# A change to a kernel

A Trainium2 kernel in raw Bass. Each change is traced through the code before it is run; then its result is given, and at the end why.

## The inputs

From the reference program:

~~~python
kernel_name = 'mk_perceiver_d4_seqx_r4_9edc8f'
~~~

The reference program's inputs, by name, type and shape:

~~~text
x: float32 [64, 32, 256]
ctx_1024: float32 [64, 257, 256]
fside_1x1xSxS2_0: float32 [1, 1, 32, 257]
mask_BxS2_ik0: int32 [64, 257]
mask_Bx1x1xS2_bf1: bool [64, 1, 1, 257]
L0_xattn_Wq_c: float32 [256, 256]
L0_xattn_bq_c: float32 [256]
L0_xattn_Wk_s: float32 [256, 256]
L0_xattn_bk_s: float32 [256]
L0_xattn_Wv_s: float32 [256, 256]
L0_xattn_bv_s: float32 [256]
L0_xattn_Wq_s: float32 [256, 256]
L0_xattn_bq_s: float32 [256]
L0_xattn_Wk_c: float32 [256, 256]
L0_xattn_bk_c: float32 [256]
L0_xattn_Wv_c: float32 [256, 256]
L0_xattn_bv_c: float32 [256]
L0_xattn_Wg: float32 [256, 512]
L0_xattn_bg: float32 [256]
L0_attn_w_q: float32 [256, 256]
L0_attn_w_k: float32 [256, 256]
L0_attn_w_v: float32 [256, 256]
L0_attn_w_o: float32 [256, 256]
L0_attn_b_o: float32 [256]
L0_ffn_ln_scale: float32 [256]
L0_ffn_ln_bias: float32 [256]
L0_ffn_attn_w: float32 [256, 256]
L0_ffn_attn_b: float32 [256]
L0_ffn_gate_w: float32 [8, 256]
L0_ffn_w1: float32 [8, 256, 1024]
L0_ffn_b1: float32 [8, 1024]
L0_ffn_w2: float32 [8, 1024, 256]
L0_ffn_b2: float32 [8, 256]
L0_ffn_next_w: float32 [256, 256]
L0_ffn_next_b: float32 [256]
L1_xattn_Wq: float32 [256, 256]
L1_xattn_bq: float32 [256]
L1_xattn_Wk: float32 [256, 256]
L1_xattn_bk: float32 [256]
L1_xattn_Wv: float32 [256, 256]
L1_xattn_bv: float32 [256]
L1_xattn_Wo: float32 [256, 256]
L1_xattn_bo: float32 [256]
L1_attn_Wq: float32 [512, 256]
L1_attn_bq: float32 [512]
L1_attn_Wk: float32 [512, 256]
L1_attn_bk: float32 [512]
L1_attn_Wv: float32 [512, 256]
L1_attn_bv: float32 [512]
L1_attn_Wo: float32 [256, 512]
L1_attn_bo: float32 [256]
L1_ffn_gamma: float32 [256]
L1_ffn_beta: float32 [256]
L1_ffn_w_q: float32 [2048, 256]
L1_ffn_keys: float32 [8, 64, 2, 128]
L1_ffn_key_in: float32 [4096, 256]
L1_ffn_key_out: float32 [4096, 256]
L2_xattn_Wq: float32 [256, 256]
L2_xattn_bq: float32 [256]
L2_xattn_Wk: float32 [256, 256]
L2_xattn_bk: float32 [256]
L2_xattn_Wv: float32 [256, 256]
L2_xattn_bv: float32 [256]
L2_xattn_Wo: float32 [256, 256]
L2_xattn_bo: float32 [256]
L2_attn_q_w: float32 [256, 256]
L2_attn_q_b: float32 [256]
L2_attn_k_w: float32 [256, 256]
L2_attn_k_b: float32 [256]
L2_attn_v_w: float32 [256, 256]
L2_attn_v_b: float32 [256]
L2_attn_o_w: float32 [256, 256]
L2_attn_o_b: float32 [256]
L2_ffn_router_w: float32 [8, 256]
L2_ffn_experts_bias: float32 [8]
L2_ffn_w1: float32 [8, 256, 512]
L2_ffn_w3: float32 [8, 256, 512]
L2_ffn_w2: float32 [8, 512, 256]
L2_ffn_sw1: float32 [1, 256, 512]
L2_ffn_sw3: float32 [1, 256, 512]
L2_ffn_sw2: float32 [1, 512, 256]
L3_xattn_Wq: float32 [256, 16, 16]
L3_xattn_Wk: float32 [256, 16, 16]
L3_xattn_Wv: float32 [256, 16, 16]
L3_xattn_Wo: float32 [16, 16, 256]
L3_attn_W_kqv: float32 [256, 768]
L3_attn_b_kqv: float32 [768]
L3_attn_W_proj: float32 [256, 256]
L3_attn_b_proj: float32 [256]
L3_attn_slopes: float32 [16]
L3_ffn_router_w: float32 [8, 256]
L3_ffn_router_bias: float32 [8]
L3_ffn_sw1: float32 [256, 512]
L3_ffn_sw3: float32 [256, 512]
L3_ffn_sw2: float32 [512, 256]
L3_ffn_ew1: float32 [8, 256, 256]
L3_ffn_ew2: float32 [8, 256, 256]
~~~

## The kernel

This version passes the check below. Parts that the changes do not touch are left out, as marked.

~~~python
from contextlib import ExitStack
import numpy as np
import concourse.bass as bass
from concourse import mybir
from concourse.alu_op_type import AluOpType as ALU
ACT = mybir.ActivationFunctionType
F32 = mybir.dt.float32
BF16 = mybir.dt.bfloat16
I32 = mybir.dt.int32
U8 = mybir.dt.uint8
U32 = mybir.dt.uint32
X = mybir.AxisListType.X
P = 128
D = 256
C = D // P
B = 64
S = 32
KEYS = 257
T = B * S
NT = T // P
BT = P // S
# ... lines 22 to 62 left out
    where, at = {}, 0
# ... lines 64 to 66 left out
    table = np.concatenate([np.asarray(a, np.float32) for a in parts.values()], axis=1)
    return np.ascontiguousarray(table), where, np.stack([lo, hi], axis=1).reshape(-1)
class Core:
    def __init__(self, nc, inputs, x_sb, const, where, packs):
# ... lines 71 to 73 left out
        self.number, self.group, self.arenas = None, (), ()
# ... lines 75 to 81 stand in the diff
        return self.const[0:rows, at:at + n]
    def rows(self, name, n=P):
# ... lines 84 to 103 left out
def semaphores(nc, tag, names):
    return {n: nc.alloc_semaphore(f"{tag}_{n}") for n in names.split()}
# ... lines 106 to 108 left out
    engine.nop(nofuse=True)
# ... lines 110 to 114 left out
def after(engine, sem, count, alone=False):
    if isinstance(count, int) and count < 1:
        return
    if alone:
        wait(engine, sem, count)
    else:
        engine.wait_ge(sem, count)
def staged_tiles(engine, turn, count=NT, first=1):
# ... lines 123 to 142 left out
def self_attention(core, tag, rope=False, alibi=False):
    nc = core.nc
    R, HH = 4, 2
    HE = HD + 1
    QA = 2 if rope else 1
    XA = QA + 1
    with ExitStack() as ctx:
        def sb(name, shape, dt=F32):
            return ctx.enter_context(nc.sbuf_tensor(f"{tag}_{name}", shape, dt))
# ... lines 152 to 158 left out
        wt = {k: pack[k] for k in "qkvo"}
# ... lines 160 to 167 left out
        probsT = sb("probsT", [P, R, BT, S])
# ... lines 169 to 180 left out
        ps_o = ps("ps_o", [P, 512])[:, 0:R * 4 * HE].rearrange("p (r g e) -> p r g e", r=R, g=4)
# ... lines 182 to 189 left out
        ident = core.table("ident")
# ... lines 191 to 201 left out
        def there(i, k):
            return not isinstance(i, int) or 0 <= i + k < NT
# ... lines 204 to 235 left out
        def _(pe):
# ... lines 237 to 251 left out
            def turn_rows(i):
# ... lines 253 to 261 left out
                if there(i, -1):
                    after(pe, s["ctxT_ready"], i - 1)
                    rows = mixed[:].rearrange("p r g d -> p (r g d)")
# ... lines 265 to 288 left out
            def values(n, slot):
# ... lines 290 to 293 left out
                for b in range(BT):
                    for c in range(C):
                        by_head = wt["v"][:, c, :].rearrange("p (a r h d) -> p a h r d", a=C, r=R, h=HH)
                        for g in range(4):
                            at = slice(32 * g, 32 * g + 32)
                            last = nc.tensor.matmul(ps_v[at, b, :], xnT[:, slot, c, S * b:S * b + S],
                                                    by_head[:, g // HH, g % HH], start=(c == 0), stop=(c == C - 1),
                                                    skip_group_check=True, tile_position=(0, 32 * g))
# ... lines 302 to 403 left out
        def _(dve):
# ... lines 405 to 420 left out
            def norm_context(n):
                dve.wait_ge(s["o_ready"], n)
                nc.vector.reciprocal(rinv[:], ps_o[:, :, :, HD]).then_inc(s["inv_ready"], 1)
# ... lines 424 to 487 left out
def cross_attention(core, tag, mask=None, mask_type=None):
    nc = core.nc
    K2 = KEYS - 1
    R, HH = 4, 2
    with ExitStack() as ctx:
        def sb(name, shape, dt=F32):
            return ctx.enter_context(nc.sbuf_tensor(f"{tag}_{name}", shape, dt))
# ... lines 495 to 506 stand in the diff
        rows = {k: pack[k] for k in ("bv", "bo") if k in pack}
        ctx_tail = pack["ctx_tail"]
        ctx_sb = sb("ctx_sb", [P, BT, C, K2])
        stats, mean, rstd = sb("stats", [P, 6]), sb("mean", [P, 2]), sb("rstd", [P, 1])
# ... lines 511 to 518 stand in the diff
        bias = sb("bias", [P, BT, KEYS]) if mask else pack["bias"]
        mask_raw = sb("mask_raw", [P, BT, KEYS], mask_type) if mask else None
# ... lines 521 to 527 stand in the diff
        x_plus_bo = sb("x_plus_bo", [P, D])
        ps_s = ps("ps_s", [P, R, 512])
# ... lines 530 to 538 stand in the diff
        first_values = (halves(ps_s[:, 1]), halves(ps_s[:, 3]), halves(ps_p[:].rearrange("p r k -> p (r k)")))
        ps_p2 = ps_kv[:].rearrange("p a (r k) -> p (a r) k", r=2)
        def is_draining(t, last):
            return last and t >= 1
        ident = core.table("ident")
        block = ctx.enter_context(nc.Block())
        @block.sync
        def _(sp):
# ... lines 547 to 549 left out
            def load_mask(i):
                sp.dma_start(mask_raw[:].rearrange("p b k -> p (b k)"),
                             mask_rows[bass.ds(i, 1), :].broadcast_to([P, BT * KEYS])).then_inc(s["mask_loaded"], 16)
# ... lines 553 to 568 left out
        def all_tiles(engine, turn):
            turn(0, first=True, last=False)
            with engine.Fori(1, NT - 1) as i:
                turn(i, first=False, last=False)
            turn(NT - 1, first=False, last=True)
        def batch(t, n, first, last):
            if (t < 0 and first) or (t >= BT and last):
# ... lines 576 to 578 left out
        def _(pool):
            def put_tail_keys(i, n):
# ... lines 581 to 600 stand in the diff
                                        ALU.mult).then_inc(per_batch["share_ready"][b], 1)
            def turn(i, first, last):
                n = i + 1
                for t in range(BT):
                    ahead, before = (batch(t + k, n, first, last) for k in (1, -1))
                    if t == 0:
                        if "bo" in rows:
                            after(pool, s["x_done"], n - 1)
                            nc.gpsimd.tensor_tensor(x_plus_bo[:], core.x[:, i, :], rows["bo"][:], ALU.add).then_inc(
                                s["x_biased"], 1)
                        if not last:
                            layer_norm_root(pool, nc, s, n + 1, mean[:], rstd[:], core.table("minus_half"))
# ... lines 613 to 640 stand in the diff
            def turn_xn(n):
                after(pe, s["x_done"], n - 2)
                pe.wait_ge(s["xn_ready"], n)
                nc.tensor.transpose(ps_q[:, 0:P], xn[:, 0:P], ident)
                nc.tensor.transpose(ps_q[:, P:D], xn[:, P:D], ident).then_inc(s["xn_turned"], 1)
            def queries(n):
                pe.wait_ge(s["xnT_ready"], n)
                for oc in range(C):
                    for c in range(C):
                        last = nc.tensor.matmul(ps_q[:, oc * P:oc * P + P], wt["q"][:, c, oc * P:oc * P + P],
                                                xnT[:, c, :], start=(c == 0), stop=(c == C - 1))
                last.then_inc(s["q_ready"], 1)
            def tail_projections():
                for oc in range(C):
                    for c in range(C):
# ... lines 656 to 664 stand in the diff
                pe.wait_ge(per_batch["ctx_loaded"][b], n * 16)
                if before:
                    pe.wait_ge(per_batch["v_kept"][before[0]], before[1])
                for oc in range(C):
                    for c in range(C):
                        last = nc.tensor.matmul(dst[:, oc, :], wt["k"][:, c, oc * P:oc * P + P],
# ... lines 671 to 681 left out
            def score(at, before):
                b, n = at
                if before:
                    pe.wait_ge(per_batch["biased_ready"][before[0]], before[1])
                pe.wait_ge(s["q_spread"], n)
                pe.wait_ge(s["tail_put"], n)
# ... lines 688 to 695 left out
            def turn_probs_1(at, before, draining):
                b, n = at
                if before:
                    pe.wait_ge(per_batch["probsT_1" if draining else "probsT_2"][before[0]], before[1])
# ... lines 700 to 703 left out
            def turn_probs_2(at, before, draining):
                b, n = at
                if draining:
                    pe.wait_ge(per_batch["v_kept"][BT - 1], n)
                    pe.wait_ge(per_batch["probsT_2"][before[0]], before[1])
                else:
                    pe.wait_ge(per_batch["probsT_1"][b], n)
                for r in range(R):
                    last = nc.tensor.transpose((ps_p2 if draining else ps_p)[:, r, :], scores[:, b, r, P:K2], ident)
                last.then_inc(per_batch["probs_turned_2"][b], 1)
# ... lines 714 to 729 stand in the diff
                    for kc in range(2):
                        for r in range(R):
# ... lines 732 to 738 stand in the diff
                pe.wait_ge(per_batch["oT_kept"][BT - 1], n)
# ... lines 740 to 744 left out
            def turn(i, first, last):
                n = i + 1
                for t in range(BT):
                    now, before, ahead, ahead2, ahead3 = (batch(t + k, n, first, last) for k in (0, -1, 1, 2, 3))
                    if first and t == 0:
                        pe.wait_ge(per_batch["v_kept"][2], 1)
                    turn_probs_1(now, before, is_draining(t - 1, last))
# ... lines 752 to 757 left out
                    turn_probs_2(now, before, is_draining(t, last))
# ... lines 759 to 771 left out
            keys((1, 1), None, first_keys[1])
            queries(1)
            values((1, 1), first_values[1])
            keys((2, 1), None, first_keys[2])
            pe.wait_ge(s["tail_values"], 1)
            values((2, 1), first_values[2])
            for b in range(2):
                pe.wait_ge(per_batch["kT_ready"][b], 1)
                pe.wait_ge(per_batch["v_kept"][b], 1)
# ... lines 781 to 785 left out
        def _(act):
            def keep_xnT(n):
                act.wait_ge(s["xn_turned"], n)
                nc.scalar.copy(xnT[:].rearrange("p c n -> p (c n)"), ps_q).then_inc(s["xnT_ready"], 1)
            def keep_q(n):
                act.wait_ge(s["q_ready"], n)
                after(act, s["q_spread"], n - 1)
                for c in range(C):
# ... lines 794 to 796 left out
                    else:
                        last = nc.scalar.copy(qT[:, c, :], ps_q[:, c * P:c * P + P])
                last.then_inc(s["qT_ready"], 1)
            def keep_tail_keys():
                act.wait_ge(s["tail_keys_ready"], 1)
                for c in range(C):
                    if "bk" in cols:
                        last = nc.scalar.activation(k_tail[:, c, :], ps_kt[:, c * B:c * B + B], ACT.Identity,
                                                    bias=cols["bk"][:, c:c + 1])
# ... lines 806 to 811 stand in the diff
                after(act, per_batch["scores_ready"][b], n - 1)
                for c in range(C):
# ... lines 814 to 816 left out
                    else:
                        last = nc.scalar.copy(kT[:, b, c, 0:K2], src[:, c, :])
                last.then_inc(per_batch["kT_ready"][b], 1)
            def exps(at, pairs):
# ... lines 821 to 825 left out
                if r == R - 1:
                    last.then_inc(per_batch["exp_ready"][b], 1)
            def keep_probs(at, before2):
                b, n = at
                act.wait_ge(per_batch["probs_turned_1"][b], n)
                if before2:
                    act.wait_ge(per_batch["o_ready"][before2[0]], before2[1])
                nc.scalar.copy(probsT[:, b % 2, 0], ps_p[:]).then_inc(per_batch["probsT_1"][b], 1)
            def keep_shares(at, before2):
                b, n = at
# ... lines 836 to 842 stand in the diff
                    now, before2, ahead, ahead3 = (batch(t + k, n, first, last) for k in (0, -2, 1, 3))
                    keep_probs(now, before2)
# ... lines 845 to 852 left out
                    keep_shares(now, before2)
                    if ahead:
# ... lines 855 to 860 stand in the diff
            keep_q(1)
            keep_keys((2, 1), first_keys[2])
            exps((0, 1), range(R))
            all_tiles(act, turn)
        @block.vector
        def _(dve):
# ... lines 867 to 871 left out
            def spread_q(n):
                dve.wait_ge(s["qT_ready"], n)
                after(dve, per_batch["scores_ready"][BT - 1], n - 1)
                for c in range(C):
                    last = nc.vector.tensor_tensor(
                        q_by_half[:, c], qT[:, c, :].rearrange("p (b q) -> p b q", b=BT).unsqueeze(2).broadcast_to(
                            [P, BT, HH, S]),
# ... lines 879 to 890 stand in the diff
                    dve.wait_ge(s["mask_bias_ready"], n)
                after(dve, per_batch["probs_turned_2"][b], n - 1)
                after(dve, per_batch["tail_share_ready"][b], n - 1)
                wait(dve, per_batch["scores_ready"][b], n)
                for r in range(R):
# ... lines 896 to 907 left out
                    last = nc.vector.tensor_tensor(v[:, b], src[:], rows["bv"][:].unsqueeze(1).broadcast_to(
                        [P, 2, D]), ALU.add)
# ... lines 910 to 912 left out
            def keep_probs(at, before2, draining):
                b, n = at
                dve.wait_ge(per_batch["probs_turned_2"][b], n)
                if before2:
                    dve.wait_ge(per_batch["o_ready"][before2[0]], before2[1])
                nc.vector.tensor_copy(probsT[:, b % 2, 1], ps_p2 if draining else ps_p[:]).then_inc(per_batch["probsT_2"][b], 1)
# ... lines 919 to 923 left out
            def weigh(at, before):
                b, n = at
# ... lines 926 to 933 stand in the diff
                dve.wait_ge(per_batch["o_weighed"][b], n)
                nc.vector.tensor_tensor(oT[:, :, b, :], weighed[:, :, 0, :], weighed[:, :, 1, :], ALU.add).then_inc(
                    per_batch["oT_kept"][b], 1)
            def add_output(i, n):
                dve.wait_ge(s["y_ready"], n)
                if "bo" in rows:
# ... lines 940 to 943 left out
            def turn(i, first, last):
                n = i + 1
                for t in range(BT):
                    now, before, before2, ahead, ahead2, ahead3 = (batch(t + k, n, first, last)
# ... lines 948 to 954 left out
                    keep_probs(now, before2, is_draining(t, last))
# ... lines 956 to 961 left out
                    weigh(now, before)
                    if not last and t == 0:
                        tile_normed(i + 1, n + 1)
# ... lines 965 to 971 stand in the diff
                keep_values((b, 1), first_values[b])
# ... lines 973 to 977 left out
def complex_attention(core, tag):
# ... lines 979 to 983 left out
    with ExitStack() as ctx:
        def sb(name, shape, dt=F32):
            return ctx.enter_context(nc.sbuf_tensor(f"{tag}_{name}", shape, dt))
# ... lines 987 to 994 left out
        bq, bk, bv, bo = (pack["b" + k] for k in "qkvo")
# ... lines 996 to 1005 left out
        probs, probsT = sb("probs", [P, S]), sb("probsT", [P, S])
# ... lines 1007 to 1013 left out
        ident = core.table("ident")
# ... lines 1015 to 1024 left out
        def there(i, k):
            return not isinstance(i, int) or 0 <= i + k < NT
# ... lines 1027 to 1057 left out
        def _(pe):
# ... lines 1059 to 1100 left out
            def scores(n, slot):
                after(pe, s["exp_ready"], n - 1)
                pe.wait_ge(s["tT_ready"], n)
                nc.tensor.matmul(ps_s, core.table("ones")[0:1, :], bias_product[:], start=True, stop=False,
                                 skip_group_check=True)
                for c in range(C):
                    for b, at in batches():
                        nc.tensor.matmul(ps_s[at, :], xnT[:, slot, c, at], w[:, c, :], start=False, stop=False,
                                         skip_group_check=True, tile_position=(0, S * b))
# ... lines 1110 to 1141 left out
        def _(act):
            def keep_products():
                act.wait_ge(s["m_ready"], 1)
                nc.scalar.copy(m[:], ps_m[:]).then_inc(s["m_kept"], 1)
            def keep_xnT(n, slot):
                after(act, s["scores_ready"], n - 2)
                act.wait_ge(s["xn_turned"], n)
                nc.scalar.copy(xnT[:, slot].rearrange("p c n -> p (c n)"), ps_t).then_inc(s["xnT_ready"], 1)
# ... lines 1150 to 1160 left out
            def keep_z(n, slot):
                after(act, s["y_ready"], n - 2)
                act.wait_ge(s["z_ready"], n)
                nc.scalar.copy(z[:, slot, :], ps_z).then_inc(s["z_kept"], 1)
# ... lines 1165 to 1179 left out
        def _(dve):
            def spread_bv():
                nc.vector.tensor_copy(bv_rows[:], bv.unsqueeze(2).broadcast_to([P, CE, P])).then_inc(s["bv_spread"], 1)
# ... lines 1183 to 1197 left out
            def turn_probs(n):
                dve.wait_ge(s["exp_ready"], n)
                after(dve, s["y_ready"], n - 1)
                nc.vector.transpose(probsT[:], probs[:]).then_inc(s["probs_turned"], 1)
# ... lines 1202 to 1209 left out
            def next_norm(i, n):
                wait(dve, s["x_done"], n)
                nc.vector.bn_stats(next_stats[:], core.x[:, i, :]).then_inc(s["next_stats_ready"], 1)
                after(dve, s["next_rstd_ready"], n - 1, alone=True)
                wait(dve, s["next_stats_ready"], n)
                nc.vector.bn_aggr(next_moments[:], next_stats[:]).then_inc(s["next_mean_ready"], 1)
# ... lines 1216 to 1227 stand in the diff
                if is_turn(i, -AHEAD):
# ... lines 1229 to 1237 left out
            next_norm(NT - 1, NT)
SEL = 2 * S
def gated_cross_attention(core, tag):
# ... lines 1241 to 1243 left out
    with ExitStack() as ctx:
        def sb(name, shape, dt=F32):
            return ctx.enter_context(nc.sbuf_tensor(f"{tag}_{name}", shape, dt))
# ... lines 1247 to 1254 left out
        wt = core.pack(tag)
        wg = wt["Wg"]
        cols = {k: wt[k] for k in ("bq_c", "bk_c", "bk_s", "bq_s", "bv_s_col")}
        rows = {k: wt[k] for k in ("bv_c", "bv_s", "bg")}
# ... lines 1259 to 1283 left out
        ident, ones = core.table("ident"), core.table("ones")
# ... lines 1285 to 1675 left out
def fixed_experts_ffn(core, tag):
    nc = core.nc
    E, HID = 8, 4 * D
    HC = HID // P
    U = NT // E
    N = U * P
    w = "L0_ffn_"
    with ExitStack() as ctx:
        def sb(name, shape, dt=F32):
            return ctx.enter_context(nc.sbuf_tensor(f"{tag}_{name}", shape, dt))
        def ps(name, shape):
            return ctx.enter_context(nc.psum_tensor(f"{tag}_{name}", shape, F32))
        s = semaphores(nc, tag, """w1_loaded w2_loaded w1_used w2_used ps_t_used flatT_ready
# ... lines 1689 to 1693 left out
        h_ready = [nc.alloc_semaphore(f"{tag}_h_ready{k}") for k in range(HC // 2)]
        h_kept = [nc.alloc_semaphore(f"{tag}_h_kept{k}") for k in range(HC // 2)]
# ... lines 1696 to 1698 left out
        w1, w2 = sb("w1", [P, C, HID]), sb("w2", [P, HC, D])
# ... lines 1700 to 1703 left out
        hT = sb("hT", [P, HC, N])
# ... lines 1705 to 1708 left out
        ps_e, ps_y = ps("ps_e", [P, C, N]), ps("ps_y", [P, U, D])
        ident = core.table("ident")
        block = ctx.enter_context(nc.Block())
        @block.sync
        def _(sp):
# ... lines 1714 to 1716 left out
            with sp.Fori(0, E) as e:
# ... lines 1718 to 1721 left out
                sp.dma_start(w2[:], w2_by_expert[e]).then_inc(s["w2_loaded"], 16)
                sp.dma_start(b2[:], core.inputs[w + "b2_col"][e]).then_inc(s["w2_loaded"], 16)
# ... lines 1724 to 1733 left out
        def _(pe):
# ... lines 1735 to 1747 left out
            def projection(n):
                after(pe, s["xaT_ready"], n - 1)
                pe.wait_ge(half_read[U - 1], n)
                for oc in range(C):
                    for c in range(C):
                        last = nc.tensor.matmul(ps_a[:, oc, :], attn_w[:, c, oc * P:oc * P + P], xn2T[:, c, :],
                                                start=(c == 0), stop=(c == C - 1))
                last.then_inc(s["attn_ready"], 1)
            def first_layer(n):
                pe.wait_ge(s["w1_loaded"], n * 32)
                pe.wait_ge(s["xaT_ready"], n)
                for k in range(HC // 2):
                    after(pe, h_kept[k], n - 1)
                    for hc in (2 * k, 2 * k + 1):
                        for c in range(C):
# ... lines 1763 to 1778 stand in the diff
                for u in range(U):
# ... lines 1780 to 1783 left out
            def turn(e, now, ahead, ahead2):
# ... lines 1785 to 1787 left out
                    first_layer(e + 1)
# ... lines 1789 to 1797 stand in the diff
            staged_tiles(pe, turn, E)
        @block.scalar
        def _(act):
# ... lines 1801 to 1803 left out
            def keep_turned(n, u):
                after(act, s["xaT_ready"], n - 1)
                act.wait_ge(turned[u], n)
                for c in range(C):
                    last = nc.scalar.copy(flatT[:, c, u * P:u * P + P], ps_t[:, c, :])
                last.then_inc(flat_read[u], 1)
                for c in range(C):
                    last = nc.scalar.activation(xn2T[:, c, u * P:u * P + P], ps_t[:, C + c, :], ACT.Identity,
                                                bias=cols["ln_bias"][:, c:c + 1], scale=cols["ln_scale"][:, c:c + 1])
                last.then_inc(half_read[u], 1)
            def gelus(n):
                after(act, s["out_ready"], n - 1)
                for k in range(HC // 2):
# ... lines 1817 to 1822 left out
                    last.then_inc(h_kept[k], 1)
                act.wait_ge(h_kept[HC // 2 - 1], n)
                act.sem_inc(s["w1_used"], 1)
            def keep_expert_output(n):
                after(act, s["y_ready"], n - 1)
                act.wait_ge(s["out_ready"], n)
                act.wait_ge(s["w2_loaded"], n * 32)
                for c in range(C):
                    last = nc.scalar.activation(eoT[:, c, :], ps_e[:, c, :], ACT.Identity, bias=b2[:, c:c + 1])
                last.then_inc(s["eoT_ready"], 1)
                act.wait_ge(s["eoT_ready"], n)
                act.sem_inc(s["w2_used"], 1)
            def turn(e, now, ahead, ahead2):
                if now:
# ... lines 1837 to 1847 stand in the diff
        @block.vector
# ... lines 1849 to 1904 left out
def normed_features(core, tag, xnT_all, router=None, prefetch=None):
    nc = core.nc
    E = 8
    with ExitStack() as ctx:
        def sb(name, shape, dt=F32):
            return ctx.enter_context(nc.sbuf_tensor(f"{tag}_{name}", shape, dt))
# ... lines 1911 to 1917 left out
        if router:
            weights, bias_row, kind, gates = router
# ... lines 1920 to 1925 left out
            weigh, share = sb("weigh", [P, NT, 2]), sb("share", [P, NT, 2])
# ... lines 1927 to 1931 left out
        ident = core.table("ident")
        block = ctx.enter_context(nc.Block())
        @block.sync
        def _(sp):
            if router:
                sp.dma_start(rw[:], core.inputs[weights]).then_inc(s["weights_loaded"], 16)
                sp.dma_start(rb[:], core.rows(bias_row)).then_inc(s["weights_loaded"], 16)
# ... lines 1939 to 2061 left out
        self.count, self.hidden, self.swiglu, self.ups = count, hidden, swiglu, 2 if swiglu else 1
# ... lines 2063 to 2072 left out
def sorted_experts_ffn(core, tag, router, routed, shared, trailing, out=None):
# ... lines 2074 to 2076 left out
    RING = 4
    GT = 4
    NG = NT // GT
    weights_name, bias_name, kind = router
    order = ([("shared", i) for i in range(NT - trailing)] + [("routed", b) for b in range(RB)]
             + [("shared", i) for i in range(NT - trailing, NT)])
    N = len(order)
# ... lines 2084 to 2086 left out
    with ExitStack() as ctx:
        def sb(name, shape, dt=F32):
            return ctx.enter_context(nc.sbuf_tensor(f"{tag}_{name}", shape, dt))
# ... lines 2090 to 2126 left out
        weigh, share = sb("weigh", [P, NT, 2]), sb("share", [P, NT, 2])
# ... lines 2128 to 2147 left out
        ident = core.table("ident")
# ... lines 2149 to 2218 left out
        def _(pe):
# ... lines 2220 to 2236 left out
                nc.tensor.matmul(ps_r[:, at], core.table("earlier"),
                                 chosen_in[:, tiles(g), :].rearrange("p t e -> p (t e)"), start=True, stop=False)
                last = nc.tensor.matmul(ps_r[:, at], core.table("ones"),
                                        earlier_in[:, tiles(g), :].rearrange("p t e -> p (t e)"), start=False, stop=True)
                if g == NG - 1:
                    last = nc.tensor.matmul(ps_r[:, COUNTS], core.table("ones"), earlier_in[:, NT, :], start=True,
                                            stop=True)
                last.then_inc(s["ranked"], 1)
            def turn_rows(n):
                which, i = order[n]
                if which == "routed":
                    pe.wait_ge(rows_loaded[i % RING], 16 * (i // RING + 1))
                    rows = xs[:, i % RING, :]
# ... lines 2250 to 2427 left out
                step(nc.vector.tensor_tensor_scan(ends[:], core.table("ones")[:, 0:E], blocks[:], 0.0, ALU.mult,
                                                  ALU.add), "block_ends")
# ... lines 2430 to 2467 left out
            def shares():
                if kind == "softmax":
                    dve.wait_ge(then["exps"], 1)
                step(nc.vector.tensor_tensor(total[:], weigh[:, :, 0], weigh[:, :, 1], ALU.add), "total")
                if kind == "sigmoid":
                    step(nc.vector.tensor_scalar(enough[:], total[:], 1e-9, None, ALU.is_gt), "enough")
                    step(nc.vector.tensor_scalar(total[:], total[:], 1e-9, None, ALU.add), "total_plus")
                step(nc.vector.reciprocal(total[:], total[:]), "inverse")
                step(nc.vector.tensor_tensor(share[:], weigh[:], total[:].unsqueeze(2).broadcast_to([P, NT, 2]),
                                             ALU.mult), "share")
                if kind == "sigmoid":
                    step(nc.vector.tensor_scalar(share[:], share[:], 0.5, None, ALU.subtract), "shifted")
                    step(nc.vector.tensor_tensor(share[:], share[:], enough[:].unsqueeze(2).broadcast_to([P, NT, 2]),
                                                 ALU.mult), "masked")
                    step(nc.vector.tensor_scalar(share[:], share[:], 0.5, None, ALU.add), "shared")
# ... lines 2483 to 2569 left out
EN = PH * K8
# ... lines 2571 to 2586 left out
        def sb(name, shape, dt=F32):
            return ctx.enter_context(nc.sbuf_tensor(f"{tag}_{name}", shape, dt))
# ... lines 2589 to 2601 left out
        ident = core.table("ident")
# ... lines 2603 to 2669 left out
def chosen_units(core, tag, xnT_all, folded, norm_scale, norm_bias, key_in, key_out, units_loaded):
    nc = core.nc
    J = NK // 2
    K = 8
    TC = NK // K
# ... lines 2675 to 2677 left out
        def sb(name, shape, dt=F32):
            return ctx.enter_context(nc.sbuf_tensor(f"{tag}_{name}", shape, dt))
# ... lines 2680 to 2689 left out
        first = sb("first", [P, 2, TC, P], BF16)
# ... lines 2691 to 2707 left out
        ps_p = ps("ps_p", [P, 2, 512])[:, :, 0:TC * J].rearrange("p h (j n) -> p h j n", j=J)
# ... lines 2709 to 2711 left out
        ps_e = ps("ps_e", [P, 4, P])
        ident = core.table("ident")
# ... lines 2714 to 2793 left out
                pe.wait_ge(s["weighed"], tile * K + (k + 3))
# ... lines 2795 to 2834 left out
                    after(act, s["weighed"], tile * K + (2 - K))
# ... lines 2836 to 2861 left out
            dve.sem_inc(s["weighed"], 2)
# ... lines 2863 to 3008 left out
        at, arrays, where[tag] = 0, [], {}
        for key, kind, name in items:
# ... lines 3011 to 3041 left out
        core = Core(nc, inputs, x_sb, const, where, packs)
        core.next_mean = ctx.enter_context(nc.sbuf_tensor("next_mean", [P, NT, 1], F32))
        core.next_rstd = ctx.enter_context(nc.sbuf_tensor("next_rstd", [P, NT, 1], F32))
# ... lines 3045 to 3087 left out
    table, where, rows = constant_tables()
# ... lines 3089 to 3150 left out
        for key, kind, name in items:
# ... lines 3152 to 3168 left out
~~~

## The check

Each version is built for the chip and then run in the instruction-level simulator with its race detector on. The run must end, and the outputs must be finite and agree with the reference within bounds. A version can fail by a data race, a semaphore race, a deadlock, NaN or inf, wrong values, a read of memory that it has not written, or a refusal by the build. The simulator fills memory that was never written with NaN and refuses most reads of bytes that still belong to an earlier tile. The race detector takes semaphore waits and drains, with what follows from them, as order. Queue order serves between TensorE's matmuls and transposes, except in the row-tile case below; on another engine it does not order a compute instruction's write after an earlier compute instruction's read, whatever the distance. It also counts as data races, when nothing orders them, two engines on one PSUM bank and 32-partition quadrant, reads included; two matmuls from different row tiles of one tiling mode into one bank and quadrant; and two Pool instructions in which different Q7 cores both read or both write the same 16 partitions, the cores being counted from each operand's start partition. A wait on an engine's compute instruction covers its earlier compute instructions. Most reads of SBUF or PSUM bytes last written under another tensor's name are refused, padding included.

## Change 1, to the kernel above

~~~diff
--- before.py
+++ after.py
@@ -75,7 +75,6 @@
         self.rows_flat = nc.dram_tensor("rows_by_expert", (REGION_BLOCKS * P, ROW), F32, kind="Internal").ap()
         self.rows_by_expert = self.rows_flat.rearrange("(b p) d -> b p d", p=P)
         self.y_by_choice = nc.dram_tensor("y_by_choice", (DUMP + ROUTED_BLOCKS * P, D), F32, kind="Internal").ap()
-        self.tail_values = nc.dram_tensor("tail_values", (B, D), F32, kind="Internal").ap()
         self.rows_cleared = nc.alloc_semaphore("rows_cleared")
     def table(self, name, rows=P):
         at, n = self.where[name]
@@ -495,12 +494,12 @@
         def ps(name, shape):
             return ctx.enter_context(nc.psum_tensor(f"{tag}_{name}", shape, F32))
         s = semaphores(nc, tag, LN_SEMS + """ xn_turned xnT_ready q_ready qT_ready q_spread
-            tail_keys_ready tail_keys tail_values_ready tail_values tail_stored first_tails rest_of_tails tail_put
+            tail_keys_ready tail_keys tail_values_ready tail_values tail_put tail_values_put
             y_ready x_biased x_done mask_loaded mask_bias_ready""")
         per_batch = {k: [nc.alloc_semaphore(f"{tag}_{k}{b}") for b in range(BT)] for k in
                      """ctx_loaded k_ready kT_ready v_ready v_kept scores_ready biased_ready max_ready
                      exp_ready inv_ready share_ready tail_share_ready probs_turned_1 probs_turned_2 probsT_1 probsT_2
-                     shares_turned shares_kept o_ready o_weighed oT_kept""".split()}
+                     shares_turned shares_kept o_ready o_with_last o_weighed oT_kept""".split()}
         pack = core.pack(tag)
         wt, wo = {k: pack[k] for k in "qkv"}, pack["o"]
         cols = {k: pack[k] for k in ("bq", "bk") if k in pack}
@@ -511,8 +510,7 @@
         xn, xnT, qT = sb("xn", [P, D]), sb("xnT", [P, C, P]), sb("qT", [P, C, P])
         q_by_half = sb("q_by_half", [P, C, BT, HH, S])
         k_tail = sb("k_tail", [P, C, B])
-        v_tail = sb("v_tail", [B, D])
-        tails = sb("tails", [P, NT, BT, P])
+        v_tail, v_last = sb("v_tail", [P, C, B]), sb("v_last", [P, C, BT])
         kT = sb("kT", [P, BT, C, KEYS])
         v = sb("v", [P, BT, 2, D])
         scores = sb("scores", [P, BT, R, KEYS])
@@ -521,7 +519,7 @@
         minus_big, rsum, rinv = sb("minus_big", [P, BT, R]), sb("rsum", [P, BT, R]), sb("rinv", [P, BT, R])
         big = sb("big", [P, BT, R])
         share, tail_share = sb("share", [P, 2, R, 32]), sb("tail_share", [P, 2, R, 32])
-        shareT = sb("shareT", [P, 2, P])
+        shareT, lastT = sb("shareT", [P, 2, 2, P]), sb("lastT", [P, P])
         probsT = sb("probsT", [P, 2, 2, R, P])
         weighed = sb("weighed", [P, C, HH, S])
         oT = sb("oT", [P, C, BT, S])
@@ -530,9 +528,9 @@
         ps_kv = ps("ps_kv", [P, 2, K2])
         ps_p = ps("ps_p", [P, R, P])
         ps_o, ps_x = ps("ps_o", [P, 512]), ps("ps_x", [P, 512])
-        ps_out, ps_share, ps_kt = ps_o[:, 0:P], ps_o[:, P:2 * P], ps_o[:, 256:256 + C * B]
+        ps_out, ps_share = ps_o[:, 0:P], ps_o[:, P:3 * P]
+        ps_kt, ps_vt = ps_o[:, 256:256 + C * B], ps_p[:].rearrange("p r k -> p (r k)")[:, 0:C * B]
         ps_q, ps_y = ps_x[:, 0:D], ps_x[:, D:2 * D]
-        ps_vt = ps_p[0:B].rearrange("p r k -> p (r k)")[:, 0:D]
         def halves(bank):
             return bank.rearrange("p (a k) -> p a k", a=2)
         first_keys = (halves(ps_s[:, 0]), halves(ps_s[:, 2]), ps_kv[:])
@@ -581,20 +579,23 @@
                 after(pool, per_batch["scores_ready"][BT - 1], n - 1)
                 nc.gpsimd.tensor_copy(kT[:, :, :, K2].rearrange("p b c -> p c b"),
                                       k_tail[:, :, bass.ds(i * BT, BT)]).then_inc(s["tail_put"], 1)
+            def put_tail_values(i, n):
+                after(pool, per_batch["o_with_last"][BT - 1], n - 1)
+                nc.gpsimd.tensor_copy(v_last[:], v_tail[:, :, bass.ds(i * BT, BT)]).then_inc(s["tail_values_put"], 1)
             def mask_bias(n):
                 if mask:
                     after(pool, per_batch["biased_ready"][BT - 1], n - 1)
                     wait(pool, s["mask_loaded"], n * 16)
                     nc.gpsimd.tensor_scalar(bias[:], mask_raw[:], 0.0, MASKED, ALU.is_equal, ALU.mult).then_inc(
                         s["mask_bias_ready"], 1)
-            def shares(i, at, before2):
+            def shares(at, before2):
                 b, n = at
                 if before2:
-                    pool.wait_ge(per_batch["o_ready"][before2[0]], before2[1])
+                    pool.wait_ge(per_batch["shares_turned"][before2[0]], before2[1])
                 pool.wait_ge(per_batch["exp_ready"][b], n)
                 nc.gpsimd.tensor_tensor(tail_share[:, b % 2], scores[:, b, :, K2].unsqueeze(2).broadcast_to([P, R, 32]),
-                                        tails[:, i, b].rearrange("p (r d) -> p r d", r=R), ALU.mult).then_inc(
-                    per_batch["tail_share_ready"][b], 1)
+                                        core.table("same_half").unsqueeze(1).broadcast_to([P, R, 32]),
+                                        ALU.mult).then_inc(per_batch["tail_share_ready"][b], 1)
                 pool.wait_ge(per_batch["inv_ready"][b], n)
                 nc.gpsimd.tensor_tensor(share[:, b % 2], rinv[:, b].unsqueeze(2).broadcast_to([P, R, 32]),
                                         core.table("same_half").unsqueeze(1).broadcast_to([P, R, 32]),
@@ -613,28 +614,18 @@
                     if not last and t == 1:
                         put_tail_keys(i + 1, n + 1)
                         mask_bias(n + 1)
+                    if not first and t == 0:
+                        put_tail_values(i, n)
                     if ahead:
-                        if first and t == BT - 1:
-                            pool.wait_ge(s["rest_of_tails"], 32)
-                        shares(i + (t + 1) // BT, ahead, before)
-            def load_tails(name, first, count):
-                of_batch = core.tail_values.rearrange("(t b) (c n) -> c t b n", b=BT, c=C)
-                at = slice(first, first + count)
-                for c in range(C):
-                    nc.gpsimd.dma_start(tails[64 * c:64 * c + 64, at], of_batch[c, at].unsqueeze(0).broadcast_to(
-                        [64, count, BT, P])).then_inc(s[name], 16)
+                        shares(ahead, before)
             layer_norm_root(pool, nc, s, 1, mean[:], rstd[:], core.table("minus_half"))
             core.wait_for_pack(pool)
             pool.wait_ge(s["tail_keys"], 1)
             put_tail_keys(0, 1)
+            mask_bias(1)
             pool.wait_ge(s["tail_values"], 1)
-            nc.gpsimd.dma_start(core.tail_values, v_tail[:]).then_inc(s["tail_stored"], 16)
-            mask_bias(1)
-            pool.wait_ge(s["tail_stored"], 16)
-            load_tails("first_tails", 0, 1)
-            load_tails("rest_of_tails", 1, NT - 1)
-            pool.wait_ge(s["first_tails"], 32)
-            shares(0, (0, 1), None)
+            put_tail_values(0, 1)
+            shares((0, 1), None)
             all_tiles(pool, turn)
         @block.tensor
         def _(pe):
@@ -656,9 +647,14 @@
                         last = nc.tensor.matmul(ps_kt[:, oc * B:oc * B + B], wt["k"][:, c, oc * P:oc * P + P],
                                                 ctx_tail[:, c, :], start=(c == 0), stop=(c == C - 1))
                 last.then_inc(s["tail_keys_ready"], 1)
-                for c in range(C):
-                    last = nc.tensor.matmul(ps_vt, ctx_tail[:, c, :], wt["v"][:, c, :],
-                                            start=(c == 0), stop=(c == C - 1))
+                for oc in range(C):
+                    for c in range(C):
+                        last = nc.tensor.matmul(ps_vt[:, oc * B:oc * B + B], wt["v"][:, c, oc * P:oc * P + P],
+                                                ctx_tail[:, c, :], start=(c == 0),
+                                                stop=(c == C - 1 and "bv" not in rows))
+                    if "bv" in rows:
+                        last = nc.tensor.matmul(ps_vt[:, oc * B:oc * B + B], rows["bv"][0:1, oc * P:oc * P + P],
+                                                core.table("ones", 1)[:, 0:B], start=False, stop=True)
                 last.then_inc(s["tail_values_ready"], 1)
             def keys(at, before, dst=ps_kv):
                 b, n = at
@@ -714,16 +710,15 @@
             def turn_shares(at, before):
                 b, n = at
                 if before:
-                    pe.wait_ge(per_batch["o_weighed"][before[0]], before[1])
+                    pe.wait_ge(per_batch["o_with_last"][before[0]], before[1])
+                pe.wait_ge(per_batch["tail_share_ready"][b], n)
+                nc.tensor.transpose(ps_share[:, P:2 * P], tail_share[:, b % 2].rearrange("p r d -> p (r d)"), ident)
                 pe.wait_ge(per_batch["share_ready"][b], n)
-                nc.tensor.transpose(ps_share, share[:, b % 2].rearrange("p r d -> p (r d)"), ident).then_inc(
+                nc.tensor.transpose(ps_share[:, 0:P], share[:, b % 2].rearrange("p r d -> p (r d)"), ident).then_inc(
                     per_batch["shares_turned"][b], 1)
             def outputs(at):
                 b, n = at
                 pe.wait_ge(per_batch["shares_kept"][b], n)
-                pe.wait_ge(per_batch["tail_share_ready"][b], n)
-                nc.tensor.matmul(ps_out, tail_share[:, b % 2].rearrange("p r d -> p (r d)"), ident, start=True,
-                                 stop=False, skip_group_check=True)
                 pe.wait_ge(per_batch["v_kept"][b], n)
                 pe.wait_ge(per_batch["probsT_2"][b], n)
                 for c in range(C):
@@ -732,7 +727,7 @@
                             of_pair = slice(32 * r, 32 * r + 32)
                             last = nc.tensor.matmul(
                                 ps_out[of_pair, 64 * c:64 * c + 64], v[:, b, kc, c * P + 32 * r:c * P + 32 * r + 32],
-                                probsT[:, b % 2, kc, r, 64 * c:64 * c + 64], start=False, stop=(kc == 1),
+                                probsT[:, b % 2, kc, r, 64 * c:64 * c + 64], start=(kc == 0), stop=(kc == 1),
                                 skip_group_check=True, tile_position=(0, 32 * r))
                 last.then_inc(per_batch["o_ready"][b], 1)
             def tile_output(n, following):
@@ -806,6 +801,9 @@
                     else:
                         last = nc.scalar.copy(k_tail[:, c, :], ps_kt[:, c * B:c * B + B])
                 last.then_inc(s["tail_keys"], 1)
+            def keep_tail_values():
+                act.wait_ge(s["tail_values_ready"], 1)
+                nc.scalar.copy(v_tail[:].rearrange("p c b -> p (c b)"), ps_vt).then_inc(s["tail_values"], 1)
             def keep_keys(at, src=ps_kv):
                 b, n = at
                 act.wait_ge(per_batch["k_ready"][b], n)
@@ -836,7 +834,8 @@
                 act.wait_ge(per_batch["shares_turned"][b], n)
                 if before2:
                     act.wait_ge(per_batch["o_weighed"][before2[0]], before2[1])
-                nc.scalar.copy(shareT[:, b % 2], ps_share).then_inc(per_batch["shares_kept"][b], 1)
+                nc.scalar.copy(shareT[:, b % 2].rearrange("p a n -> p (a n)"), ps_share).then_inc(
+                    per_batch["shares_kept"][b], 1)
             def turn(i, first, last):
                 n = i + 1
                 for t in range(BT):
@@ -855,6 +854,7 @@
                         exps(ahead, range(1, R))
             core.wait_for_pack(act)
             keep_tail_keys()
+            keep_tail_values()
             keep_keys((0, 1), first_keys[0])
             keep_xnT(1)
             keep_keys((1, 1), first_keys[1])
@@ -879,12 +879,6 @@
                         core.table("half_of_feature").unsqueeze(1).unsqueeze(3).broadcast_to([P, BT, HH, S]),
                         ALU.mult)
                 last.then_inc(s["q_spread"], 1)
-            def keep_tail_values():
-                dve.wait_ge(s["tail_values_ready"], 1)
-                if "bv" in rows:
-                    nc.vector.tensor_tensor(v_tail[:], ps_vt, rows["bv"][0:B], ALU.add).then_inc(s["tail_values"], 1)
-                else:
-                    nc.vector.tensor_copy(v_tail[:], ps_vt).then_inc(s["tail_values"], 1)
             def maxima(at):
                 b, n = at
                 if mask:
@@ -926,8 +920,16 @@
                 if before:
                     dve.wait_ge(per_batch["oT_kept"][before[0]], before[1])
                 dve.wait_ge(per_batch["shares_kept"][b], n)
+                dve.wait_ge(s["tail_values_put"], n)
                 dve.wait_ge(per_batch["o_ready"][b], n)
-                nc.vector.tensor_tensor(weighed[:].rearrange("p c h q -> p (c h q)"), ps_out, shareT[:, b % 2],
+                for c in range(C):
+                    of_chunk = slice(64 * c, 64 * c + 64)
+                    last = nc.vector.scalar_tensor_tensor(lastT[:, of_chunk], shareT[:, b % 2, 1, of_chunk],
+                                                          v_last[:, c, b:b + 1], ps_out[:, of_chunk], ALU.mult,
+                                                          ALU.add)
+                last.then_inc(per_batch["o_with_last"][b], 1)
+                dve.wait_ge(per_batch["o_with_last"][b], n)
+                nc.vector.tensor_tensor(weighed[:].rearrange("p c h q -> p (c h q)"), lastT[:], shareT[:, b % 2, 0],
                                         ALU.mult).then_inc(per_batch["o_weighed"][b], 1)
                 if b == 0:
                     after(dve, s["y_ready"], n - 1)
@@ -965,7 +967,6 @@
             tile_stats(0, 1)
             tile_normed(0, 1)
             core.wait_for_pack(dve)
-            keep_tail_values()
             keep_values((0, 1), first_values[0])
             spread_q(1)
             for b in (1, 2):
@@ -1216,12 +1217,12 @@
             def turn(i, par):
                 if there(i, 0):
                     maxima(i + 1)
-                if there(i, -1):
-                    next_norm(i - 1, i)
                 if there(i, 3):
                     norm_stats(dve, nc, s, i + 4, core.x[:, i + 3, :], stats[:], mean[:])
                 if there(i, 0):
                     turn_probs(i + 1)
+                if there(i, -1):
+                    next_norm(i - 1, i)
                 if there(i, 3):
                     after(dve, s["xn_turned"], i + 3)
                     normed(dve, nc, s, i + 4, core.x[:, i + 3, :], xn[:], mean[:], rstd[:])
@@ -1763,16 +1764,17 @@
                             last = nc.tensor.matmul(ps_h[:, k, hc % 2, :], w1[:, c, hc * P:hc * P + P], xaT[:, c, :],
                                                     start=(c == 0), stop=(c == C - 1))
                     last.then_inc(h_ready[k], 1)
-            def second_layer(n):
-                pe.wait_ge(s["w2_loaded"], n * 32)
-                after(pe, s["eoT_ready"], n - 1)
-                for oc in range(C):
-                    for hc in range(HC):
-                        if oc == 0 and hc % 2 == 0:
-                            pe.wait_ge(h_kept[hc // 2], n)
-                        last = nc.tensor.matmul(ps_e[:, oc, :], w2[:, hc, oc * P:oc * P + P], hT[:, hc, :],
-                                                start=(hc == 0), stop=(hc == HC - 1))
-                last.then_inc(s["out_ready"], 1)
+            def second_layer(n, oc):
+                if oc == 0:
+                    pe.wait_ge(s["w2_loaded"], n * 32)
+                    after(pe, s["eoT_ready"], n - 1)
+                for hc in range(HC):
+                    if oc == 0 and hc % 2 == 0:
+                        pe.wait_ge(h_kept[hc // 2], n)
+                    last = nc.tensor.matmul(ps_e[:, oc, :], w2[:, hc, oc * P:oc * P + P], hT[:, hc, :],
+                                            start=(hc == 0), stop=(hc == HC - 1))
+                if oc == C - 1:
+                    last.then_inc(s["out_ready"], 1)
             def next_projection(n):
                 after(pe, s["y_kept"], n - 1)
                 pe.wait_ge(s["eoT_ready"], n)
@@ -1789,9 +1791,12 @@
                 if ahead:
                     turn_normed(e + 2, 0)
                 if now:
-                    second_layer(e + 1)
+                    second_layer(e + 1, 0)
                 if ahead:
                     turn_normed(e + 2, 1)
+                if now:
+                    second_layer(e + 1, 1)
+                if ahead:
                     projection(e + 2)
                 if now:
                     next_projection(e + 1)
@@ -1837,11 +1842,9 @@
                     gelus(e + 1)
                 if ahead:
                     keep_turned(e + 2, 0)
+                    keep_turned(e + 2, 1)
                 if now:
                     keep_expert_output(e + 1)
-                if ahead:
-                    keep_turned(e + 2, 1)
-                if now:
                     act.wait_ge(s["y_kept"], e + 1)
                     nc.scalar.activation(y[:], y[:], ACT.Gelu).then_inc(s["gelu_ready"], 1)
             staged_tiles(act, turn, E)
~~~

### Trace

1. Hunks in order.
- Core: the DRAM tensor `tail_values` goes.
- Cross semaphores: `tail_stored`, `first_tails`, `rest_of_tails` go. `tail_values_put` and four `o_with_last` come, a net of +2.
- Cross SBUF: `v_tail` becomes [P,C,B]. `v_last` [P,C,BT] and `lastT` [P,P] are new, `shareT` becomes [P,2,2,P], and `tails` (32 KiB per partition) goes.
- Cross PSUM: `ps_share` is `ps_o` columns 128:384, `ps_kt` is 256:384, `ps_vt` is `ps_p` columns 0:128 on all partitions.
- Pool: `put_tail_values` is new, `shares` multiplies by `same_half`, and the DMAs go.
- PE: tail values are projected transposed with a K=1 bias matmul, `turn_shares` does two transposes, and `outputs` loses the seeding matmul and uses `start=(kc == 0)`.
- ACT: `keep_tail_values` moves here from DVE, and `keep_shares` copies 256 columns.
- DVE: `weigh` gets two `scalar_tensor_tensor` into `lastT`.
- Complex attention: `next_norm` moves after `turn_probs`.
- Experts: `second_layer` is split by `oc`, and ACT does `keep_turned(e + 2, 1)` earlier.

2. Does the algebra hold? `ps_out` has partition 32r+d (feature in chunk) and column 64c+(h,q). `v_last[:, c, b:b+1]` is feature c*128+p of batch b. `tail_share` has rows (c,h,q) and columns (r,d), so its transpose has the layout of `ps_out`. `lastT = shareT[...,1]*v_last + ps_out`, then times `shareT[...,0]`, which is `rinv*same_half` transposed. Wrong halves become 0 through the second factor. `same_half` appears twice in the tail term, harmless if it is a 0/1 table, as its use on `share` needs. The values match the old form.

3. Is the transposed tail projection right? lhsT `wt["v"][:, c, oc*128:+128]` with rhs `ctx_tail[:, c, :]` gives [128,64] at columns `oc*64`. The bias lhsT `rows["bv"][0:1, ...]` is [1,128] and the rhs is one row of ones, 64 wide. `complex_attention` uses `core.table("ones")[0:1, :]` as a lhsT for a 128-row output, so the table is wide enough. With `bv`, `stop` falls on the bias matmul. The oc=1 start clears bits of oc=0, but that group is finished and its data stays. The copy `p c b -> p (c b)` agrees with `oc*B+b`.

4. `outputs` without its seed: does each start harm an open group? The order is c, kc, r. For c=0: kc=0 starts r=0..3, each in its own quadrant, and kc=1 adds. For c=1: kc=0 clears the bits of the whole bank in quadrant r, the PSUM rule of the Trainium skill. The c=0 columns are finished by then and only bits are cleared. The `ps_share` bits do not matter, since a transpose there is not accumulated. Both c halves are written in full, all 128 partitions. Different column tiles may share the bank. Closed.

5. PSUM bank `ps_o` is touched by three engines.
- PE transposes of batch b wait `o_with_last[before]`, after both DVE reads of `ps_out`, since the increment sits on the second.
- ACT's read for the previous batch ended before `outputs(before)`, which waited `shares_kept`.
- ACT reads batch b after `shares_turned[b]`, incremented by the second transpose.
- `outputs(b)` waits `shares_kept[b]`, and DVE reads after `shares_kept[b]` and `o_ready[b]`.
- First trip: the tail transpose overwrites `ps_kt`. Pool waited `tail_keys` 1 before `shares((0, 1), None)`, and PE waits `tail_share_ready[0]` 1, so ACT's read is ordered.
No overlap is left.

6. Bank `ps_p` at start: ACT reads `ps_vt` and increments `tail_values`. PE still has `pe.wait_ge(s["tail_values"], 1)` before `values((2, 1), first_values[2])`, the `ps_p` view. `turn_probs_1` later waits `v_kept[2]`. Closed.

7. `share` and `tail_share` slots: `shares(ahead, before)` at t=2 writes batch 3, slot 1, after `shares_turned[1]` reaches n. Both transposes read slot 1 before that increment. At t=0 of a middle tile it writes batch 1 after `shares_turned[3]` reaches n-1. At the first t=0 slot 1 is unused. PE reads each after its own `*_ready[b]`. No other reader remains, because the matmul on `tail_share` is gone.

8. `shareT`: ACT overwrites slot b%2 after `o_weighed[before2]`, which follows the DVE reads of both halves. `lastT`: the next batch's write waits `oT_kept[before]`, whose instruction was issued after the wait on `o_weighed`, so the read of `lastT` is finished. The read of `lastT` waits `o_with_last[b]` at n, which covers both writes. `weighed` is written after the same `oT_kept` wait.

9. `v_last`: the first write follows `tail_values` 1. Tile n's write waits `o_with_last[3]` at n-1, after all reads for n-1. DVE waits `tail_values_put` at n. Puts: one before the turns, then one at t=0 of i=1..15, ending at 16 = NT. The last slice is 60:64, inside 64.

10. Can that new Pool wait close a cycle? At turn i, t=0, Pool waits for `weigh((3, n-1))`. That weigh needs `share` of batch (3,n-1), issued at t=2 of the previous turn, and `tail_values_put` n-1. `shares((0, n))` was issued at t=3 of the previous turn, and `mask_bias(n)` and `put_tail_keys` for n at its t=1. Still behind the wait are `shares((1, n))` and later ones, which `turn_shares` of batch (1,n) needs. The call site of `turn_shares` is left out, but its `before` wait on `o_with_last` of the preceding batch places it after that weigh. No cycle shows.

11. Startup: ACT waits `tail_keys_ready`, then `tail_values_ready`. PE makes both in one `tail_projections` with no wait on ACT between them. Pool no longer waits for DMAs. The early `mask_bias(1)` depends only on the mask load.

12. Operand legality: `scalar_tensor_tensor` has one PSUM tensor (`ps_out`), one SBUF tensor and a [P,1] SBUF scalar, all starting at partition 0. The Trainium skill's VectorE limit of one PSUM tensor input is kept. Pool touches SBUF only.

13. Complex attention: `turn_probs(i + 1)` waits `exp_ready` i+1 and `y_ready` i. Neither is shown to depend on `next_mean_ready`. `norm_stats(i + 4)` now precedes the `x_done` wait in `next_norm`. Could it have leaned on that wait for the previous read of `mean`? The body of `norm_stats` is left out, so this cannot be settled from it. The buffers differ (`next_stats`, `next_moments`), and no printed line shows a lost order.

14. Experts, PE: `second_layer(e+1, 0)` needs `w2_loaded`, `eoT_ready` e and `h_kept`, none of which waits for ACT's `keep_turned(e+2, 1)`. PE then turns u=1, runs oc=1 and increments `out_ready`, and ACT reads `ps_e` after it. `projection(e+2)` waits `half_read[1]`, supplied earlier on ACT than before. For oc=1, `w2_loaded` and the `h_kept` waits were passed at oc=0 on the same queue. `ps_e` gets no ACT read between the halves.

15. ACT's earlier write of `flatT`, u=1, keeps `after(act, s["xaT_ready"], n - 1)`. `keep_expert_output` now follows `turned[1]`, which PE issues before `out_ready`, so the orders agree. The DVE body that supplies the u=1 rows is left out; a printed line making it wait for this turn's `eoT_ready` does not exist.

16. Weighing: no printed line shows a fault. The riskiest new access is the second transpose region shared with `ps_kt` and read in the bank where DVE reads `ps_out`; `pe.wait_ge(per_batch["o_with_last"][before[0]], before[1])`, `outputs`' wait on `shares_kept` and, on the first trip, the wait on `tail_share_ready` close it. What remains uncertain is the hidden `norm_stats` and the hidden DVE order in the experts. The forecast is a pass.

Verdict before the run: it passes the check (chance of passing: 86 in 100).

### Result

The version passed the check. It also gave the right result on a Trainium2 chip.

## Why change 1 passed

A near version failed with a data race:

~~~text
PsumBankConflict: PSUM bank conflict (core 0): Activation READ(l1x_ps_o) and the earlier PE WRITE(l1x_ps_o) both use PSUM bank 6, partitions 0-31, and nothing orders them: the earlier instruction is PE instruction #2875 and engine Activation is only synchronized with PE instructions through #2870.
Prior Instruction I-3557 :  PE Matmult out=[dt.float32@l1x_ps_o_set+448:[[512, 128], [1, 64]]] in=[dt.float32@weights0_1_set+2628:[[5386, 128], [1, 64]], dt.float32@weights0_1_set+1408:[[5386, 128], [1, 128]]] start_tensor_calc=False stop_tensor_calc=False tile_size=(128, 128) tile_position=(0, 0) 
[cut]
~~~

From that version to this one:

~~~diff
--- before.py
+++ after.py
@@ -530,5 +530,5 @@
         ps_o, ps_x = ps("ps_o", [P, 512]), ps("ps_x", [P, 512])
         ps_out, ps_share = ps_o[:, 0:P], ps_o[:, P:3 * P]
-        ps_kt, ps_vt = ps_o[:, 256:256 + C * B], ps_o[:, 384:384 + C * B]
+        ps_kt, ps_vt = ps_o[:, 256:256 + C * B], ps_p[:].rearrange("p r k -> p (r k)")[:, 0:C * B]
         ps_q, ps_y = ps_x[:, 0:D], ps_x[:, D:2 * D]
         def halves(bank):
@@ -581,5 +581,5 @@
                                       k_tail[:, :, bass.ds(i * BT, BT)]).then_inc(s["tail_put"], 1)
             def put_tail_values(i, n):
-                after(pool, per_batch["o_weighed"][BT - 1], n - 1)
+                after(pool, per_batch["o_with_last"][BT - 1], n - 1)
                 nc.gpsimd.tensor_copy(v_last[:], v_tail[:, :, bass.ds(i * BT, BT)]).then_inc(s["tail_values_put"], 1)
             def mask_bias(n):
@@ -711,5 +711,5 @@
                 b, n = at
                 if before:
-                    pe.wait_ge(per_batch["o_weighed"][before[0]], before[1])
+                    pe.wait_ge(per_batch["o_with_last"][before[0]], before[1])
                 pe.wait_ge(per_batch["tail_share_ready"][b], n)
                 nc.tensor.transpose(ps_share[:, P:2 * P], tail_share[:, b % 2].rearrange("p r d -> p (r d)"), ident)
@@ -769,4 +769,5 @@
             values((1, 1), first_values[1])
             keys((2, 1), None, first_keys[2])
+            pe.wait_ge(s["tail_values"], 1)
             values((2, 1), first_values[2])
             for b in range(2):
~~~

The easiest place to break is the startup use of PSUM. PE issues the tail-key matmuls into `ps_kt`, increments `tail_keys_ready`, and goes straight on to the tail-value matmuls. ACT meanwhile reads `ps_kt`, in the `ps_o` bank, and its only printed wait on PE before that read is `act.wait_ge(s["tail_keys_ready"], 1)`.

The near version put `ps_vt` at `ps_o[:, 384:384 + C * B]`. Its message shows a PE matmul into `l1x_ps_o_set+448`, which is 384 + 64, the `oc` = 1 half of `ps_vt`. Activation was synchronized only through #2870 while the write is #2875. The reader is likely `keep_tail_keys`.

Disjoint columns do not help. The checker and the Trainium skill's PSUM page both forbid two engines on one bank and 32-partition quadrant at once.

Here `ps_vt` lies in `ps_p`, so that unordered PE write is in another bank. The move brings its own reuse: `first_values[2]` is a view of `ps_p`. `pe.wait_ge(s["tail_values"], 1)` before `values((2, 1), first_values[2])` holds PE until ACT has copied `ps_vt`.

Later, the tail transposes over the old `ps_kt` columns follow `tail_share_ready`. Pool makes that only after `tail_keys`. The `o_with_last` wait keeps them behind the DVE reads of `ps_out`. The result was also right on the chip.

The trace in hindsight. Step 6 did most: it closed the reuse of `ps_p` with the `tail_values` wait. Steps 5 and 7 to 9 closed the slots and the new waits. Steps 1 and 6 place `ps_vt` in `ps_p`, but no step asks whether ACT's `ps_kt` read could meet the tail-value matmuls that PE issues next, the hazard in the near version.

Step 11 is false in "Pool no longer waits for DMAs": with a mask, `wait(pool, s["mask_loaded"], n * 16)` remains; only the waits on the tail DMAs went.

Steps 10, 13 and 15 rested on left-out lines (the `turn_shares` call site, `norm_stats`, the experts' DVE body). The run settles these doubts for this version.

To carry over. When a startup result is placed in PSUM, check its bank, not its columns, against another engine's pending read of the previous result, and then check the bank's next writer for a wait on the reader.
